# A change to a kernel

A Trainium2 kernel in raw Bass for eight cores. Each change is traced through the code before it is run; then its result is given, and at the end why.

## The inputs

From the reference program:

~~~python
kernel_name = 'mk_lm_tower_d2_tok_ids2048_r4_9e42ef'
~~~

The reference program's inputs, by name, type and shape, before any split over the cores:

~~~text
x: int32 [4, 512]
L0_tok_ts_w: float32 [129]
L0_tok_pos_w: float32 [1023]
L0_attn_wq_a: float32 [384, 512]
L0_attn_q_norm_w: float32 [384]
L0_attn_wq_b: float32 [3072, 384]
L0_attn_wkv_a: float32 [192, 512]
L0_attn_kv_norm_w: float32 [128]
L0_attn_wkv_b: float32 [4096, 128]
L0_attn_wo: float32 [512, 2048]
L0_ffn_w_gate_up: float32 [2816, 512]
L0_ffn_w_down: float32 [512, 1408]
L1_attn_wq: float32 [512, 512]
L1_attn_wk: float32 [512, 256]
L1_attn_wv: float32 [512, 256]
L1_attn_wo: float32 [512, 512]
L1_ffn_c_fc: float32 [512, 2048]
L1_ffn_c_proj: float32 [512, 2048]
~~~

## The kernel

This version passes the check below. Parts that the changes do not touch are left out, as marked.

~~~python
from contextlib import ExitStack
import numpy as np
import concourse.bass as bass
from concourse import mybir
F32 = mybir.dt.float32
F32R = mybir.dt.float32r
BF16 = mybir.dt.bfloat16
I32 = mybir.dt.int32
ALU = mybir.AluOpType
ACT = mybir.ActivationFunctionType
AX = mybir.AxisListType.X
P = 128
NCORES = 8
S = 512
D = 512
TT = S // P
NT = TT
KT = D // P
QT = TT // 2
NH = 16
# ... lines 21 to 32 left out
HD = 32
SCALE1 = float(HD) ** -0.5
# ... lines 35 to 41 left out
def constants(half):
# ... lines 43 to 54 left out
    inv = (1.0 / 10000.0 ** (np.arange(0, HD, 2, dtype=np.float32) / HD)).astype(np.float32)
    ang = (pos[:, None] * inv[None, :]).astype(np.float32)
    cos, sin = np.cos(ang), np.sin(ang)
    t = np.concatenate([np.repeat(cos, 2, 1), np.stack([-sin, sin], -1).reshape(S, HD)], 1)
    t = t.reshape(TT, P, 2 * HD)
    c[:, C_RK1:C_RK1 + TT * 2 * HD] = t.transpose(1, 0, 2).reshape(P, -1)
    t = t[QT * half:QT * (half + 1)] * SCALE1
    c[:, C_RQ1:C_RQ1 + QT * 2 * HD] = t.transpose(1, 0, 2).reshape(P, -1)
# ... lines 63 to 75 left out
def tower_kernel(nc, a, out):
    ctx = ExitStack()
    with ctx:
# ... lines 79 to 86 left out
        def flat(ap):
            return ap.rearrange("p a n -> p (a n)")
        PS = ctx.enter_context(nc.psum_tensor("PS", [P, 8, 512], F32))
        H = sb("H", [P, NT, D])
        CST = sb("CST", [P, C_N])
# ... lines 92 to 100 left out
        ident = CST[:, C_ID:C_ID + P]
# ... lines 102 to 112 left out
        def barrier(eng, clears=False):
# ... lines 114 to 126 left out
        FXN, HP, RA, RB = TOK, TOK[:, 0:QT, :], TOK[:, QT, :], TOK[:, QT + 1, :]
# ... lines 128 to 254 left out
        def e_pool(eng):
# ... lines 256 to 264 left out
            def rms(n):
                eng.wait_ge(ssq_ready, 2 * n + 2)
                eng.tensor_scalar(MSQ[:, n, :], SSQ[:, n, :], 1e-6, 1.0, ALU.add, ALU.mult).then_inc(msq_ready, 1)
# ... lines 268 to 285 left out
        def e_act(eng):
# ... lines 287 to 292 left out
            def weights(*heads):
                for h in heads:
# ... lines 295 to 298 left out
                    eng.activation(flat(WQKE[:, u, :, :]), PS[:, QK_BANK, 0:QLORA], ACT.Copy).then_inc(wqk_sb, 1)
                    eng.wait_ge(wvo_ps, h + 1)
                    eng.activation(head_out_weights(h), PS[:, VO_BANK, :], ACT.Copy, scale=KVW).then_inc(wvo_sb, 1)
            def xnt(n):
# ... lines 303 to 305 left out
                eng.activation(flat(XNT[:, n % 2, :, :]), PS[:, XT_BANK0, :], ACT.Copy).then_inc(xt_ready, 1)
# ... lines 307 to 312 left out
            def latents(n):
# ... lines 314 to 317 left out
                eng.activation(CN[:, n % 2, :], RAW_C, ACT.Copy, scale=RMS[:, n, 0:1]).then_inc(latent_ready, 1)
                eng.activation(QL[:, n % 2, :], RAW_Q, ACT.Copy, scale=RMS[:, n, 1:2]).then_inc(latent_ready, 1)
            def high(n):
                f = OPS[:, :, n * P:(n + 1) * P]
                eng.wait_ge(kt_ps, n + 1)
                eng.activation(f[:, KH, :], KP_TURNED, ACT.Copy).then_inc(hi_ready, 1)
                for k in range(QK):
                    eng.activation(f[:, QH + k, :], PS[:, TURN_BANK0, k * P:(k + 1) * P], ACT.Copy, scale=QNS[:, k:k + 1])\
                       .then_inc(hi_ready, 1)
                eng.activation(f[:, CH_, :], C_TURNED, ACT.Copy, scale=KVW).then_inc(hi_ready, 1)
                eng.activation(f[:, VH, :], CN[:, n % 2, :], ACT.Copy).then_inc(hi_ready, 1)
# ... lines 329 to 366 left out
        def e_dve(eng):
# ... lines 368 to 401 left out
            def add_pos(n):
# ... lines 403 to 405 left out
                eng.tensor_tensor(H[:, n, :], PS[:, n % 2, :], POSW[:, n * P:n * P + D], ALU.add).then_inc(h_ready, 1)
            def moments(n):
# ... lines 408 to 412 left out
                eng.tensor_scalar(LNS[:, LSQ, n:n + 1], MV[:, n, 1:2], 1e-5, None, ALU.add).then_inc(ln_var_ready, 1)
# ... lines 414 to 419 left out
            def rope_key(n):
# ... lines 421 to 431 left out
                for r in range(2):
                    eng.tensor_tensor(KP[:, u, r * ROPE:(r + 1) * ROPE], KR[:, u, 0, :], KR[:, u, 1, :],
                                      ALU.add).then_inc(kp_ready, 1)
# ... lines 435 to 463 left out
            eng.tensor_copy(IDB[:, :], ident).then_inc(s_pre, 1)
# ... lines 465 to 495 left out
        def e_pe(eng):
# ... lines 497 to 520 left out
            def xt(n):
# ... lines 522 to 526 left out
                for k in range(KT):
                    mm = eng.transpose(PS[:, XT_BANK0, k * P:(k + 1) * P], XN[:, n % 2, k * P:(k + 1) * P], ident)
# ... lines 529 to 542 left out
            def turn(n):
# ... lines 544 to 547 left out
                eng.transpose(KP_TURNED, KP[:, u, :], ident)
                eng.wait_ge(latent_ready, 2 * n + 2)
                eng.transpose(C_TURNED, CN[:, u, :], ident)
                for k in range(QK):
                    mm = eng.transpose(PS[:, TURN_BANK0, k * P:(k + 1) * P], QL[:, u, k * P:(k + 1) * P], ident)
# ... lines 553 to 706 left out
        def weight_round(eng, i):
            eng.wait_ge(fw_mul, i - NATURAL + 1)
            eng.tensor_scalar(piece_rows(i)[1], FW[:, i % RING, 0:ring_cols(i)], MAGIC, MAGIC, ALU.add, ALU.subtract)\
# ... lines 710 to 747 left out
        wqkv_loaded = sem("wqkv_loaded"); wo_loaded = sem("wo_loaded")
# ... lines 749 to 763 left out
        def mean_dve(eng):
            eng.wait_ge(mean_ps, 1)
            sums = PS[:, 4, 0:SUMS].rearrange("p (w i) -> p w i", w=2)
            eng.tensor_reduce(WSUM[:, :], sums, AX, ALU.add).then_inc(mean_ready, 1)
# ... lines 768 to 771 left out
        def piece_round(eng, i):
# ... lines 773 to 776 left out
            eng.tensor_scalar(w, w, WSC[:, scale:scale + 1], MAGIC, ALU.mult, ALU.add).then_inc(piece_rounded, 1)
# ... lines 778 to 781 left out
        def piece_out(eng, i):
            if i < PIECES // 2:
                q = CFQ[:, i // 2, (i % 2) * PIECE:(i % 2 + 1) * PIECE]
            else:
                k = 2 * (i - PIECES // 2)
                q = flat(CPQ[:, k:k + 2, :])
            eng.wait_ge(piece_clipped, i + 1)
            eng.activation(q, GW[:, i % GRING, :], ACT.Copy, bias=-MAGIC).then_inc(piece_used, 1)
# ... lines 790 to 817 left out
        def split_product(eng, out, lhs, rhs, start, stop, skip=False):
# ... lines 819 to 821 left out
        def rope(eng, j):
# ... lines 823 to 833 left out
            eng.tensor_tensor(QPF[:, :], QPF[:, :], QPC[:, :], ALU.add).then_inc(qp_sum, 1)
# ... lines 835 to 839 left out
        def rope_high(eng, j):
            eng.wait_ge(qp_sum, units_to(j))
            for e in range(2):
                eng.activation(rope_stack(j, e)[rows_of(e), :], QPF[rows_of(e), :], ACT.Copy).then_inc(qp_hi, 1)
# ... lines 844 to 952 left out
        def a_act(eng):
            def query_high(h, u):
                eng.wait_ge(qn_ps, h + 1)
                eng.activation(QNH[:, u, :], PS[:, QB, :], ACT.Copy).then_inc(qn_hi, 1)
            def turned_high(h, u, i):
                eng.wait_ge(pt_ps, h * 3 + i)
                if i == 1:
                    eng.activation(PTH[:, 0, 0:P], PS[:, PTB, 0:P], ACT.Copy)
                col = P if i == 1 else 0
                eng.activation(PTH[:, 0:i + 1, i * P:(i + 1) * P],
                               PS[:, PTB, col:col + (i + 1) * P].rearrange("p (k q) -> p k q", q=P), ACT.Copy).then_inc(pt_hi, 1)
# ... lines 964 to 970 left out
            def weights_high(h, u):
                eng.activation(VOH[:, u, :], head_out_weights(h), ACT.Copy).then_inc(vo_hi, 1)
            def out_high(h, u, part=None):
                q = out_part(part)
                eng.wait_ge(ot_ps, out_count(h, part))
                eng.activation(OTH[:, u, q], PS[:, QB, q], ACT.Copy).then_inc(ot_hi, 1)
# ... lines 977 to 1002 left out
        def a_pe(eng):
# ... lines 1004 to 1032 left out
            def turn(h, u, i):
# ... lines 1034 to 1036 left out
                if i == 1:
                    eng.transpose(PS[:, PTB, 0:P], PR[:, 0, 0:P], ident)
                col = P if i == 1 else 0
                for k in range(i + 1):
                    mm = eng.transpose(PS[:, PTB, col + k * P:col + (k + 1) * P], PR[:, i, k * P:(k + 1) * P], ident)
# ... lines 1042 to 1093 left out
        KC = KVH * HD
        KT1 = sb("KT1", [P, KVH, S], F32R)
        VB = sb("VB", [P, TT, KVH, HD + 1], F32)
        BXT = sb("BXT", [P, TT, KT, P], F32)
        QXT = sb("QXT", [P, QT, KT, P], F32)
# ... lines 1099 to 1104 left out
        STKK = sb("STKK", [P, KVH, 4, HD], F32R)
# ... lines 1106 to 1134 left out
        def rstd_pool(eng, n, moments, s_moments, s_v, s_rstd, rows=(LSQ, LRSTD, LNM)):
            sq, rs, nm = (LNS[:, r, n:n + 1] for r in rows)
            eng.wait_ge(s_moments, 2 * n + 2)
            eng.tensor_scalar(sq, moments[:, n, 1:2], 1e-5, 1.0, ALU.add, ALU.mult).then_inc(s_v, 1)
# ... lines 1139 to 1145 left out
        def attention_residual(eng, t):
            eng.wait_ge(w_done, t + 1)
            eng.tensor_tensor(H[:, t, :], PS[:, t, :], H[:, t, :], ALU.add).then_inc(res_done, 1)
            eng.wait_ge(res_done, t + 1)
            moments_dve(eng, t, H, STAT, MV, f_moments_ready)
        def fx_norm_pool(eng, n):
            eng.wait_ge(f_rstd_ready, n + 1)
            eng.tensor_scalar(FXN[:, n, :], H[:, n, :], LNS[:, LNM, n:n + 1], LNS[:, LRSTD, n:n + 1], ALU.add, ALU.mult)\
               .then_inc(f_normed, 1)
        def fx_round_pool(eng, n):
            eng.wait_ge(f_step_ready, 2 * n + 2)
            eng.tensor_scalar(FXN[:, n, :], FXN[:, n, :], LNS[:, LRX, n:n + 1], MAGIC, ALU.mult, ALU.add).then_inc(f_rounded, 1)
        def fx_act(eng, n):
            eng.wait_ge(f_turned_ps, n + 1)
            eng.activation(flat(FXT[:, n, :, :]), PS[:, 0, :], ACT.Copy, bias=-MAGIC).then_inc(f_turned, 1)
# ... lines 1161 to 1167 left out
        def fx_pe(eng, n):
# ... lines 1169 to 1171 left out
            for k in range(KT):
                mm = eng.transpose(PS[:, 0, k * P:(k + 1) * P], FXN[:, n, k * P:(k + 1) * P], ident)
# ... lines 1174 to 1177 left out
        def key_rotate_dve(eng, n):
# ... lines 1179 to 1181 left out
            src, c0 = PS[:, KEY_BANK[n], 0:KC], C_RK1 + n * 2 * HD
            cos = CST[:, c0:c0 + HD].unsqueeze(1).to_broadcast([P, KVH, HD])
            eng.tensor_tensor(KA[:, :].rearrange("p (h d) -> p h d", d=HD), src.rearrange("p (h d) -> p h d", d=HD),
                              cos, ALU.mult).then_inc(k_rotations, 1)
            x = src.rearrange("p (h d e) -> p h d e", d=HD // 2, e=2)
            y = KB[:, :].rearrange("p (h d e) -> p h d e", d=HD // 2, e=2)
            sn = CST[:, c0 + HD:c0 + 2 * HD].rearrange("p (d e) -> p d e", e=2)
            for e in range(2):
                eng.tensor_tensor(y[:, :, :, e], x[:, :, :, 1 - e],
                                  sn[:, :, e].unsqueeze(1).to_broadcast([P, KVH, HD // 2]), ALU.mult).then_inc(k_rotations, 1)
        def key_low_dve(eng, n):
            eng.wait_ge(k_high, n + 1)
            k = STKK[:, :, :, :].rearrange("p h (x y) d -> p h x y d", y=2)
            for x in range(2):
                eng.tensor_tensor(k[:, :, x, 1, :], KS[:, :].rearrange("p (h d) -> p h d", d=HD),
                                  k[:, :, x, 0, :].bitcast(F32), ALU.subtract).then_inc(k_low, 1)
        def own_tokens_dve(eng):
            own, other = CST[:, C_OWN:C_OWN + 1], CST[:, C_OWN + 1:C_OWN + 2]
            eng.wait_ge(k_turned, NT)
            eng.tensor_scalar(QXT[:, :, :, :], BXT[:, QT:, :, :], other, None, ALU.mult).then_inc(q_own_ready, 1)
            eng.wait_ge(q_own_ready, 1)
            eng.scalar_tensor_tensor(QXT[:, :, :, :], BXT[:, 0:QT, :, :], own, QXT[:, :, :, :], ALU.mult, ALU.add)\
               .then_inc(q_own_ready, 1)
        def key_sum_pool(eng, n):
# ... lines 1206 to 1208 left out
            eng.tensor_tensor(KS[:, :], KA[:, :], KB[:, :], ALU.add).then_inc(k_rotated, 1)
        def key_norm_pool(eng, n):
# ... lines 1211 to 1213 left out
            eng.tensor_scalar(BXN[:, n % 2, :], H[:, n, :], LNS[:, KNM, n:n + 1], LNS[:, KRSTD, n:n + 1],
                              ALU.add, ALU.mult).then_inc(k_normed, 1)
        def key_inputs_act(eng, n):
            eng.wait_ge(k_turned_ps, n + 1)
            eng.activation(flat(BXT[:, n, :, :]), PS[:, KEY_BANK[n], :], ACT.Copy).then_inc(k_turned, 1)
        def key_values_act(eng, n):
            eng.wait_ge(k_rotations, 3 * n + 3)
            eng.activation(VB[:, n, :, 0:HD], PS[:, KEY_BANK[n], KC:].rearrange("p (h d) -> p h d", d=HD), ACT.Copy).then_inc(k_values_ready, 1)
        def key_high_act(eng, n):
# ... lines 1223 to 1226 left out
            src = KS[:, :].rearrange("p (h d) -> p h d", d=HD)
            eng.activation(k[:, :, :, 0, :], src.unsqueeze(2).to_broadcast([P, KVH, 2, HD]), ACT.Copy).then_inc(k_high, 1)
        def key_turned_act(eng, n):
            for c in range(KVH // 4):
                eng.wait_ge(k_stack_ps, 2 * n + c + 1)
                eng.activation(KT1[:, 4 * c:4 * c + 4, n * P:(n + 1) * P],
                               PS[:, KTB[c], :].rearrange("p (g q) -> p g q", q=P), ACT.Copy).then_inc(k_stacked, 1)
        def key_inputs_pe(eng, n):
# ... lines 1235 to 1240 left out
            for k in range(KT):
                mm = eng.transpose(PS[:, KEY_BANK[n], k * P:(k + 1) * P], BXN[:, n % 2, k * P:(k + 1) * P], ident)
# ... lines 1243 to 1250 left out
        def key_turn_pe(eng, n):
# ... lines 1252 to 1255 left out
            for c in range(KVH // 4):
                for k in range(4):
                    mm = eng.transpose(PS[:, KTB[c], k * P:(k + 1) * P],
                                       STKK[:, 4 * c + k, :, :].rearrange("p x d -> p (x d)").bitcast(F32), ident)
# ... lines 1260 to 1266 left out
        def f_sync(eng):
            eng.dma_start(WB[:, :, :], a["wqkv"].rearrange("(k p) n -> p k n", p=P)).then_inc(wqkv_loaded, 16)
            eng.dma_start(WO1[:, :, :], a["wo1"].rearrange("(k p) n -> p k n", p=P)).then_inc(wo_loaded, 16)
            for i in range(GRING):
                piece_load(eng, i)
        def f_dve(eng):
# ... lines 1273 to 1284 left out
            def hidden(n, u):
# ... lines 1286 to 1296 left out
                eng.tensor_scalar(HR[:, u, :], HM[:, u, :], FS[:, u, V_RH:V_RH + 1], MAGIC, ALU.mult, ALU.add)\
                   .then_inc(f_hidden_rounded, 1)
            def residual(n, u):
                eng.wait_ge(f_down_ps, n + 1)
                eng.scalar_tensor_tensor(FO[:, :], PS[:, 7, :], FS[:, u, V_SH:V_SH + 1], SW[:, ROWS1:],
                                         ALU.mult, ALU.mult).then_inc(f_out_scaled, 1)
                eng.wait_ge(f_out_scaled, n + 1)
                eng.tensor_tensor(H[:, n, :], H[:, n, :], FO[:, :], ALU.add).then_inc(f_out_added, 1)
# ... lines 1305 to 1307 left out
            eng.memset(VB[:, :, :, HD:HD + 1], 1.0).then_inc(ones_ready, 1)
            eng.wait_ge(fw_rows, 32)
            fx_dve(eng, 2)
            def step(n, u, on):
# ... lines 1312 to 1320 left out
                if on(-2):
                    residual(n - 2, u)
                    key_moments_dve(eng, n - 2)
                if last:
                    residual(n - 1, 1 - u)
# ... lines 1326 to 1366 left out
        def f_act(eng):
# ... lines 1368 to 1374 left out
            def hidden_turned(n, u, *pieces):
                if n >= 2:
                    eng.wait_ge(f_down_ps, n - 1)
                for c in pieces:
                    k0, k1 = 4 * c, min(4 * c + 4, IT)
                    eng.wait_ge(f_hidden_ps, HTURNS * n + c + 1)
                    eng.activation(flat(HT[:, u, k0:k1, :]), PS[:, HT_BANK[c], 0:(k1 - k0) * P], ACT.Copy, bias=-MAGIC)\
# ... lines 1382 to 1411 left out
        def f_pe(eng):
# ... lines 1413 to 1417 left out
                    eng.wait_ge(res_done, 3 + k)
                else:
                    eng.wait_ge(f_up_scaled, k - 1)
                for k in range(KT):
                    eng.matmul(PS[:, 1 + 2 * s, 0:w], FXT[:, n, k, :], W1Q[:, k, c0:c0 + w], start=(k == 0), stop=(k == KT - 1))
                    mm = eng.matmul(PS[:, 2 + 2 * s, 0:w], FXT[:, n, k, :], W1Q[:, k, INTER + c0:INTER + c0 + w],
                                    start=(k == 0), stop=(k == KT - 1))
                mm.then_inc(f_up_ps, 1)
            def turn(n, u, *pieces):
                eng.wait_ge(f_hidden_rounded, n + 1)
                if n >= 2:
                    eng.wait_ge(k_stacked, 2)
                for c in pieces:
                    if c == 2:
                        eng.wait_ge(f_hidden_turned, HTURNS * n + 1)
                    elif n:
                        eng.wait_ge(f_hidden_turned, HTURNS * n)
                    for k in range(4 * c, min(4 * c + 4, IT)):
                        mm = eng.transpose(PS[:, HT_BANK[c], k % 4 * P:(k % 4 + 1) * P], HR[:, u, k * P:(k + 1) * P], ident)
                    mm.then_inc(f_hidden_ps, 1)
            def down(n, u):
                if n:
                    eng.wait_ge(f_out_scaled, n)
                for k in range(IT):
                    if k % 4 == 0:
                        eng.wait_ge(f_hidden_turned, HTURNS * n + k // 4 + 1)
                    mm = eng.matmul(PS[:, 7, :], HT[:, u, k, :], W2Q[:, k, :], start=(k == 0), stop=(k == IT - 1))
                mm.then_inc(f_down_ps, 1)
            fx_pe(eng, 0)
            def step(n, u, on):
                last = n == NT
                if on(0):
                    eng.wait_ge(f_turned, n + 1)
                    up(n, u, 0)
                if n == 0:
                    fx_pe(eng, 1)
                if n == 1:
                    fx_pe(eng, 2)
                if on(-2):
                    turn(n - 2, u, 2)
                    down(n - 2, u)
                if last:
                    turn(n - 1, 1 - u, 0, 1, 2)
                    down(n - 1, 1 - u)
                if on(0):
                    up(n, u, 1)
                if n == 1:
                    fx_pe(eng, 3)
                if on(-3):
                    key_turn_pe(eng, n - 3)
                if on(0):
                    up(n, u, 2)
                if on(-2):
                    key_inputs_pe(eng, n - 2)
                    key_products_pe(eng, n - 2)
                if on(-1) and not last:
                    turn(n - 1, 1 - u, 0, 1)
            pipeline(step, 1)
        early_stack.close()
        arena_f.close()
        CFQ = sb("CFQ", [P, KT, FF], F32R)
        CPQ = sb("CPQ", [P, FF // P, D], BF16)
        with ExitStack() as ar:
            RS = sb("RS", [P, QT, D], F32, ar)
            AO, AOT = RS, QXT
            STK = sb("STK", [P, NH, 4, HD], F32R, ar)
            QT1 = sb("QT1", [P, NH, QT * P], F32R, ar)
            NM1 = sb("NM1", [P, 3, 2], F32, ar)
            PE1 = sb("PE1", [P, 3, 2, S], F32, ar)
            PT1 = sb("PT1", [P, 3, 2, S], F32, ar)
            RS1 = sb("RS1", [P, 2, 2], F32, ar)
        own_rows_ready = sem("own_rows_ready"); b_rotations = sem("b_rotations"); b_rotated = sem("b_rotated")
        b_high = sem("b_high"); b_low = sem("b_low")
        b_stack_ps = sem("b_stack_ps"); b_stacked = sem("b_stacked"); b_scores_ps = sem("b_scores_ps")
        b_max_ready = sem("b_max_ready"); b_exp_ready = sem("b_exp_ready")
        b_turned_ps = sem("b_turned_ps"); b_turned0 = sem("b_turned0"); b_turned1 = sem("b_turned1")
        b_values_ps = sem("b_values_ps"); b_recip_ready = sem("b_recip_ready"); b_out_ready = sem("b_out_ready")
        b_out_ps = sem("b_out_ps"); b_out_turned = sem("b_out_turned"); b_project_ps = sem("b_project_ps")
        b_residual_added = sem("b_residual_added")
        UN = NH // 2 * QT
# ... lines 1498 to 1505 stand in the diff
            for i in range(GRING, PIECES):
                piece_load(eng, i)
        def b_pool(eng):
            key_sum_pool(eng, 2)
            piece_round(eng, 0)
            key_sum_pool(eng, 3)
            piece_round(eng, 1)
            for i in range(2, PIECES):
                piece_round(eng, i)
        def b_dve(eng):
            def rotate(t):
                eng.wait_ge(q_products_ps, t + 1)
                if t:
                    eng.wait_ge(b_rotated, t)
                src, c0 = PS[:, 1 + t, :], C_RQ1 + t * 2 * HD
                cos = CST[:, c0:c0 + HD].unsqueeze(1).to_broadcast([P, NH, HD])
                eng.tensor_tensor(RA.rearrange("p (h d) -> p h d", d=HD), src.rearrange("p (h d) -> p h d", d=HD),
                                  cos, ALU.mult).then_inc(b_rotations, 1)
                x = src.rearrange("p (h d e) -> p h d e", d=HD // 2, e=2)
                y = RB.rearrange("p (h d e) -> p h d e", d=HD // 2, e=2)
                sn = CST[:, c0 + HD:c0 + 2 * HD].rearrange("p (d e) -> p d e", e=2)
                for e in range(2):
                    eng.tensor_tensor(y[:, :, :, e], x[:, :, :, 1 - e],
                                      sn[:, :, e].unsqueeze(1).to_broadcast([P, NH, HD // 2]), ALU.mult).then_inc(b_rotations, 1)
            def query_sum(t):
                eng.wait_ge(b_rotations, 3 * t + 3)
                eng.tensor_tensor(RS[:, t, :], RA, RB, ALU.add).then_inc(b_rotated, 1)
            def low(t, g):
                eng.wait_ge(b_high, 2 * t + g + 1)
                h = slice(g * NH // 2, (g + 1) * NH // 2)
                r = RS[:, t, :].rearrange("p (h d) -> p h d", d=HD)[:, h, :]
                eng.tensor_tensor(STK[:, h, 2:4, :], r.unsqueeze(2).to_broadcast([P, NH // 2, 2, HD]),
                                  STK[:, h, 0:2, :].bitcast(F32), ALU.subtract).then_inc(b_low, 1)
            def own_rows():
                eng.wait_ge(own_rows_ready, 1)
                eng.scalar_tensor_tensor(HP, H[:, QT:, :], CST[:, C_OWN + 1:C_OWN + 2], HP, ALU.mult, ALU.add)\
                   .then_inc(own_rows_ready, 1)
            key_rotate_dve(eng, 2)
            own_tokens_dve(eng)
            mean_dve(eng)
            key_low_dve(eng, 2)
            key_rotate_dve(eng, 3)
            own_rows()
            key_low_dve(eng, 3)
            rotate(0)
            query_sum(0)
            low(0, 0)
            low(0, 1)
            rotate(1)
            query_sum(1)
            low(1, 0)
            def top(m):
                eng.wait_ge(b_scores_ps, m + 1)
                if m >= 3:
                    eng.wait_ge(b_exp_ready, 2 * m - 4)
                eng.tensor_reduce(NM1[:, m % 3, :], PS[:, 2 * (m % 2):2 * (m % 2) + 2, :], AX, ALU.max, negate=True)\
                   .then_inc(b_max_ready, 1)
# ... lines 1563 to 1569 stand in the diff
                eng.tensor_tensor(AO[:, t, c:c + 2 * HD].rearrange("p (r d) -> p r d", d=HD), o[:, :, 0:HD],
                                  RS1[:, m % 2, :].unsqueeze(2).to_broadcast([P, 2, HD]), ALU.mult).then_inc(b_out_ready, 1)
            def turned(m):
                eng.wait_ge(b_turned_ps, m + 1)
                if m >= 3:
                    eng.wait_ge(b_values_ps, m - 2)
                eng.tensor_copy(PT1[:, m % 3, 0, :], PS[:, 4, :]).then_inc(b_turned0, 1)
            for m in range(UN + LN):
                if m < UN:
                    top(m)
                if m == 0:
                    low(1, 1)
                if LT <= m < UN + LT:
                    turned(m - LT)
                if 1 <= m <= PIECES:
# ... lines 1585 to 1590 stand in the diff
                if t:
                    eng.wait_ge(b_stack_ps, QCHUNKS * (t - 1) + QCHUNKS // 2 * (g + 1))
                h = slice(g * NH // 2, (g + 1) * NH // 2)
                r = RS[:, t, :].rearrange("p (h d) -> p h d", d=HD)[:, h, :]
                eng.activation(STK[:, h, 0:2, :], r.unsqueeze(2).to_broadcast([P, NH // 2, 2, HD]), ACT.Copy).then_inc(b_high, 1)
            def stacks(t, g):
                for c in range(QCHUNKS // 2 * g, QCHUNKS // 2 * (g + 1)):
                    i = QCHUNKS * t + c
                    eng.wait_ge(b_stack_ps, i + 1)
                    eng.activation(QT1[:, 4 * c:4 * c + 4, t * P:(t + 1) * P],
                                   PS[:, stack_bank(i), :].rearrange("p (g q) -> p g q", q=P), ACT.Copy).then_inc(b_stacked, 1)
            key_inputs_act(eng, 3)
            eng.activation(HP, H[:, 0:QT, :], ACT.Copy, scale=CST[:, C_OWN:C_OWN + 1]).then_inc(own_rows_ready, 1)
            key_values_act(eng, 2)
            key_high_act(eng, 2)
            key_turned_act(eng, 2)
            key_values_act(eng, 3)
            key_high_act(eng, 3)
            key_turned_act(eng, 3)
            high(0, 0)
            high(0, 1)
            stacks(0, 0)
            high(1, 0)
            stacks(0, 1)
            high(1, 1)
            def exps(m):
                eng.wait_ge(b_max_ready, m + 1)
                if m >= 3:
                    eng.wait_ge(b_turned_ps, m - 2)
                for r in range(2):
                    eng.activation(PE1[:, m % 3, r, :], PS[:, 2 * (m % 2) + r, :], ACT.Exp,
                                   bias=NM1[:, m % 3, r:r + 1]).then_inc(b_exp_ready, 1)
            def turned(m):
                eng.wait_ge(b_turned_ps, m + 1)
# ... lines 1625 to 1630 stand in the diff
                if m < UN:
# ... lines 1632 to 1647 stand in the diff
                    i = QCHUNKS * t + c
                    if c % (QCHUNKS // 2) == 0:
                        eng.wait_ge(b_low, i // (QCHUNKS // 2) + 1)
                    if i >= 3:
                        eng.wait_ge(b_stacked, i - 2 if i < QCHUNKS + 2 else i - 1)
                    for k in range(4):
                        mm = eng.transpose(PS[:, stack_bank(i), k * P:(k + 1) * P],
                                           STK[:, 4 * c + k, :, :].rearrange("p x d -> p (x d)").bitcast(F32), ident)
                    mm.then_inc(b_stack_ps, 1)
            key_inputs_pe(eng, 3)
            mean_pe(eng)
            key_products_pe(eng, 3)
            key_turn_pe(eng, 2)
            query_products_pe(eng, 0)
            key_turn_pe(eng, 3)
            query_products_pe(eng, 1)
            eng.wait_ge(k_stacked, 2 * NT)
            stacks(0, 0)
            stacks(0, 1)
            eng.wait_ge(k_rotations, 3 * NT)
            eng.wait_ge(k_values_ready, NT)
            eng.wait_ge(mean_ready, 1)
            def scores(m):
                t, hp = divmod(m, NH // 2)
                if m >= 2:
                    eng.wait_ge(b_exp_ready, 2 * m - 2)
                else:
                    eng.wait_ge(b_rotations, 3 * m + 3)
                eng.wait_ge(b_stacked, QCHUNKS * t + hp // 2 + 1)
                for r in range(2):
                    mm = eng.matmul(PS[:, 2 * (m % 2) + r, :], QT1[:, 2 * hp + r, t * P:(t + 1) * P],
                                    KT1[:, hp, :], start=True, stop=True)
                mm.then_inc(b_scores_ps, 1)
            def turn(m):
                eng.wait_ge(b_exp_ready, 2 * m + 2)
                if m >= 1:
                    eng.wait_ge(b_turned0, m)
                    eng.wait_ge(b_turned1, m)
                else:
                    eng.wait_ge(b_stacked, QCHUNKS)
                for r in range(2):
                    for c in range(TT):
                        mm = eng.transpose(PS[:, 4 + r, c * P:(c + 1) * P], PE1[:, m % 3, r, c * P:(c + 1) * P], ident)
                mm.then_inc(b_turned_ps, 1)
            def values(m):
                t, hp = divmod(m, NH // 2)
                eng.wait_ge(b_turned0, m + 1)
                eng.wait_ge(b_turned1, m + 1)
                if m >= 2:
                    eng.wait_ge(b_out_ready, m - 1)
                else:
# ... lines 1699 to 1709 stand in the diff
                    turn(m - LT)
                if 1 <= m <= 2:
# ... lines 1712 to 1724 stand in the diff
            GST = sb("GST", [P, QT, 6], F32, ar)
            GMV = sb("GMV", [P, QT, 2], F32, ar)
            GXN = sb("GXN", [P, QT, D], F32, ar)
            GXH = sb("GXH", [P, QT, D], F32R, ar)
            GXL = sb("GXL", [P, QT, D], F32R, ar)
            GV = sb("GV", [P, QT, 8], F32, ar)
            GPK = sb("GPK", [P, QT, CHUNKS], F32, ar)
            GR1 = sb("GR1", [P, QT, FF], F32, ar)
            GQ = sb("GQ", [P, QT, FF], BF16, ar)
            GT = sb("GT", [P, QT, FK, P], BF16, ar)
        g_moments_ready = sem("g_moments_ready")
        g_var_ready = sem("g_var_ready"); g_rstd_ready = sem("g_rstd_ready"); g_normed = sem("g_normed")
        g_turned_ps = sem("g_turned_ps"); g_high = sem("g_high")
        g_low = sem("g_low"); g_up_ps = sem("g_up_ps"); g_relu_ready = sem("g_relu_ready")
        g_peak_ready = sem("g_peak_ready"); g_max_ready = sem("g_max_ready"); g_scale_ready = sem("g_scale_ready")
        g_square_ready = sem("g_square_ready")
        g_steps_ready = sem("g_steps_ready"); g_steps_ps = sem("g_steps_ps"); g_down_ps = sem("g_down_ps")
        g_out_added = sem("g_out_added"); g_scale_parts = sem("g_scale_parts")
        g_steps_turned = [sem("g_tc0"), sem("g_tc1")]
        XT_BANK, TURN_BANK, PROJ_BANK = (0, 5), (5, 6), (7, 0)
# ... lines 1745 to 1753 stand in the diff
            def norm(n):
                eng.wait_ge(g_rstd_ready, n + 1)
                eng.tensor_scalar(GXN[:, n, :], prow(n), GMV[:, n, 0:1], LNS[:, LRSTD, n:n + 1],
                                  ALU.subtract, ALU.mult).then_inc(g_normed, 1)
            def low(n):
                eng.wait_ge(g_high, n + 1)
                eng.tensor_tensor(GXL[:, n, :], PS[:, XT_BANK[n], :], GXH[:, n, :].bitcast(F32), ALU.subtract).then_inc(g_low, 1)
            def peak(n, c):
                eng.wait_ge(g_relu_ready, CHUNKS * n + c + 1)
                eng.tensor_reduce(GPK[:, n, c:c + 1], GR1[:, n, c * 512:(c + 1) * 512], AX, ALU.max).then_inc(g_peak_ready, 1)
                if c == CHUNKS - 1:
                    eng.wait_ge(g_peak_ready, CHUNKS * (n + 1))
                    eng.tensor_reduce(GV[:, n, V_AM:V_AM + 1], GPK[:, n, :], AX, ALU.max).then_inc(g_max_ready, 1)
            def rounded(n, c):
                eng.wait_ge(g_square_ready, CHUNKS * n + c + 1)
                q = slice(c * 512, (c + 1) * 512)
                eng.tensor_scalar(GQ[:, n, q], GR1[:, n, q], MAGIC, MAGIC, ALU.add, ALU.subtract).then_inc(g_steps_ready, 1)
            def turned(c):
                eng.wait_ge(g_steps_ps, CHUNKS + c + 1)
                dst, src = turned_copy(1, c)
                eng.tensor_copy(dst, src).then_inc(g_steps_turned[1], 1)
            def fin(n):
                eng.wait_ge(g_scale_parts, 4 * n + 4)
# ... lines 1777 to 1786 stand in the diff
            low(1)
            for c in range(CHUNKS):
                peak(0, c)
            peak(1, 0)
            rounded(0, 0)
            peak(1, 1)
            rounded(0, 1)
            rounded(0, 2)
            peak(1, 2)
            rounded(0, 3)
            peak(1, 3)
            rounded(1, 0)
            for c in range(1, CHUNKS):
                rounded(1, c)
                turned(c - 1)
            turned(CHUNKS - 1)
            fin(0)
            fin(1)
        def g_pool(eng):
            def token_scales(n):
                v = GV[:, n, :]
                eng.wait_ge(g_max_ready, n + 1)
                eng.tensor_tensor(v[:, V_AM:V_AM + 1], v[:, V_AM:V_AM + 1], v[:, V_AM:V_AM + 1], ALU.mult).then_inc(g_scale_parts, 1)
                eng.wait_ge(g_scale_parts, n * 4 + 1)
                eng.tensor_scalar(v[:, V_AM:V_AM + 1], v[:, V_AM:V_AM + 1], 1e-5, None, ALU.max).then_inc(g_scale_parts, 1)
                eng.wait_ge(g_scale_parts, n * 4 + 2)
                eng.tensor_scalar(v[:, V_AM:V_AM + 1], v[:, V_AM:V_AM + 1], 1.0 / 255.0, 1.0, ALU.mult, ALU.mult)\
                   .then_inc(g_scale_parts, 1)
                eng.wait_ge(g_scale_parts, n * 4 + 3)
                eng.tensor_tensor(v[:, G_C:G_C + 1], v[:, V_AM:V_AM + 1], NHALF[:, 0:1], ALU.pow).then_inc(g_scale_ready, 1)
                eng.tensor_tensor(v[:, G_ST:G_ST + 1], v[:, V_AM:V_AM + 1], WSC[:, 1:2], ALU.mult).then_inc(g_scale_parts, 1)
            for n in range(QT):
                rstd_pool(eng, n, GMV, g_moments_ready, g_var_ready, g_rstd_ready)
            for n in range(QT):
                token_scales(n)
        def g_act(eng):
            def high(n):
                eng.wait_ge(g_turned_ps, n + 1)
                eng.activation(GXH[:, n, :], PS[:, XT_BANK[n], :], ACT.Copy).then_inc(g_high, 1)
            def relu(n, c):
                eng.wait_ge(g_up_ps, CHUNKS * n + c + 1)
                eng.activation(GR1[:, n, c * 512:(c + 1) * 512], PS[:, 1 + c, :], ACT.Relu, scale=WSC[:, 0:1])\
                   .then_inc(g_relu_ready, 1)
            def squared(n, c):
                eng.wait_ge(g_scale_ready, n + 1)
                r = GR1[:, n, c * 512:(c + 1) * 512]
                eng.activation(r, r, ACT.Square, scale=GV[:, n, G_C:G_C + 1]).then_inc(g_square_ready, 1)
            def turned(c):
                eng.wait_ge(g_steps_ps, c + 1)
                dst, src = turned_copy(0, c)
                eng.activation(dst, src, ACT.Copy).then_inc(g_steps_turned[0], 1)
            high(0)
            relu(0, 0)
            high(1)
            for c in range(1, CHUNKS):
                relu(0, c)
            relu(1, 0)
            squared(0, 0)
            squared(0, 1)
            relu(1, 1)
            squared(0, 2)
            squared(0, 3)
            relu(1, 2)
            turned(0)
            turned(1)
            relu(1, 3)
            turned(2)
            turned(3)
            for c in range(CHUNKS):
                squared(1, c)
        def g_pe(eng):
            def xt(n):
                eng.wait_ge(g_normed, n + 1)
                for k in range(KT):
                    mm = eng.transpose(PS[:, XT_BANK[n], k * P:(k + 1) * P], GXN[:, n, k * P:(k + 1) * P], ident)
                mm.then_inc(g_turned_ps, 1)
            def up(n, c):
                if n:
                    eng.wait_ge(g_relu_ready, c + 1)
                elif 1 + c == OUT_BANK[1]:
                    eng.wait_ge(b_residual_added, 2)
# ... lines 1868 to 1873 left out
            def turn(n, c):
# ... lines 1875 to 1878 left out
                else:
                    eng.wait_ge(g_low, QT)
# ... lines 1881 to 1884 left out
            def proj(n, c):
                eng.wait_ge(g_steps_turned[n], c + 1)
                if n == 0 and c == 0:
                    eng.wait_ge(b_residual_added, 1)
# ... lines 1889 to 1892 left out
            out_product(eng, 1)
# ... lines 1894 to 1903 left out
            for n in range(QT):
# ... lines 1905 to 1913 left out
        def _(eng):
# ... lines 1915 to 1923 left out
            for t in range(QT):
                eng.wait_ge(g_out_added, t + 1)
                eng.dma_start(out[t * P:(t + 1) * P, :], prow(t)).then_inc(s_out, 16)
            eng.wait_ge(s_out, 16 * QT)
# ... lines 1928 to 1993 left out
    for core in range(NCORES):
# ... lines 1995 to 2001 left out
def kernel(**inputs):
# ... lines 2003 to 2009 left out
    out = nc.dram_tensor("out_0", (QT * P, D), F32, kind="ExternalOutput").ap()
# ... lines 2011 to 2015 left out
~~~

## The check

Each version is built for the chip and then run in the instruction-level simulator with its race detector on. The run must end, and the outputs must be finite and agree with the reference within bounds. A version can fail by a data race, a semaphore race, a deadlock, NaN or inf, wrong values, a read of memory that it has not written, or a refusal by the build. The simulator fills memory that was never written with NaN and refuses most reads of bytes that still belong to an earlier tile.

## Change 1, to the kernel above

~~~diff
--- before.py
+++ after.py
@@ -1498,8 +1498,11 @@
         def prow(n):
             return HP[:, n, :]
         LT, LV, LN = 2, 3, 4
-        OUT_BANK = (7, 4)
+        OUT_BANK, OUT_TURNED = (7, 4), (7, 5)
         QCHUNKS = NH // 4
+        TURN0_AT = UN - 3
+        def value_col(m):
+            return m % 2 * 2 * P
         def stack_bank(i):
             return 5 + i % 3 if i < QCHUNKS else 6 + i % 2
         def b_sync(eng):
@@ -1563,7 +1566,7 @@
             def norm_out(m):
                 t, hp = divmod(m, NH // 2)
                 eng.wait_ge(b_values_ps, m + 1)
-                o = PS[:, 6 + m % 2, 0:2 * (HD + 1)].rearrange("p (r d) -> p r d", d=HD + 1)
+                o = PS[:, 6, value_col(m):value_col(m) + 2 * (HD + 1)].rearrange("p (r d) -> p r d", d=HD + 1)
                 eng.reciprocal(RS1[:, m % 2, :], o[:, :, HD]).then_inc(b_recip_ready, 1)
                 eng.wait_ge(b_recip_ready, m + 1)
                 c = 2 * hp * HD
@@ -1585,6 +1588,7 @@
                     piece_cut(eng, m - 1)
                 if m >= LN:
                     norm_out(m - LN)
+            residual(eng, 0)
         def b_act(eng):
             def high(t, g):
                 eng.wait_ge(b_rotated, t + 1)
@@ -1625,6 +1629,9 @@
                 if m >= 3:
                     eng.wait_ge(b_values_ps, m - 2)
                 eng.activation(PT1[:, m % 3, 1, :], PS[:, 5, :], ACT.Copy).then_inc(b_turned1, 1)
+            def out_copy(t):
+                eng.wait_ge(b_out_ps, t + 1)
+                eng.activation(flat(AOT[:, t, :, :]), PS[:, OUT_TURNED[t], :], ACT.Copy).then_inc(b_out_turned, 1)
             for m in range(UN + LT):
                 if m >= LT:
                     turned(m - LT)
@@ -1632,16 +1639,19 @@
                     exps(m)
                 if m < 2:
                     stacks(1, m)
+                if m == TURN0_AT + 1:
+                    out_copy(0)
                 if 2 <= m < PIECES + 2:
                     piece_out(eng, m - 2)
-            for t in range(QT):
-                eng.wait_ge(b_out_ps, t + 1)
-                eng.activation(flat(AOT[:, t % 2, :, :]), PS[:, 4 + t, :], ACT.Copy).then_inc(b_out_turned, 1)
+            out_copy(1)
         def out_product(eng, t):
             eng.wait_ge(b_out_turned, t + 1)
             for k in range(KT):
                 mm = eng.matmul(PS[:, OUT_BANK[t], :], AOT[:, t, k, :], WO1[:, k, :], start=(k == 0), stop=(k == KT - 1))
             mm.then_inc(b_project_ps, 1)
+        def residual(eng, t):
+            eng.wait_ge(b_project_ps, t + 1)
+            eng.tensor_tensor(prow(t), PS[:, OUT_BANK[t], :], prow(t), ALU.add).then_inc(b_residual_added, 1)
         def b_pe(eng):
             def stacks(t, g):
                 for c in range(QCHUNKS // 2 * g, QCHUNKS // 2 * (g + 1)):
@@ -1699,11 +1709,18 @@
                     eng.wait_ge(b_stacked, QT * QCHUNKS)
                 for r in range(2):
                     for c in range(TT):
-                        mm = eng.matmul(PS[:, 6 + m % 2, r * (HD + 1):(r + 1) * (HD + 1)],
+                        mm = eng.matmul(PS[:, 6, value_col(m) + r * (HD + 1):value_col(m) + (r + 1) * (HD + 1)],
                                         PT1[:, m % 3, r, c * P:(c + 1) * P], VB[:, c, hp, :],
                                         start=(c == 0), stop=(c == TT - 1))
                 mm.then_inc(b_values_ps, 1)
+            def out_turn(t):
+                eng.wait_ge(b_out_ready, NH // 2 * (t + 1))
+                for k in range(KT):
+                    mm = eng.transpose(PS[:, OUT_TURNED[t], k * P:(k + 1) * P], AO[:, t, k * P:(k + 1) * P], ident)
+                mm.then_inc(b_out_ps, 1)
             for m in range(UN + LV):
+                if m == UN:
+                    out_product(eng, 0)
                 if m < UN:
                     scores(m)
                 if LT <= m < UN + LT:
@@ -1712,13 +1729,11 @@
                     stacks(1, m - 1)
                 if m >= LV:
                     values(m - LV)
-            for t in range(QT):
-                eng.wait_ge(b_out_ready, NH // 2 * (t + 1))
-                for k in range(KT):
-                    mm = eng.transpose(PS[:, 4 + t, k * P:(k + 1) * P], AO[:, t, k * P:(k + 1) * P], ident)
-                mm.then_inc(b_out_ps, 1)
-            eng.wait_ge(wo_loaded, 16)
-            out_product(eng, 0)
+                if m == TURN0_AT:
+                    out_turn(0)
+                if m == UN - 1:
+                    eng.wait_ge(wo_loaded, 16)
+            out_turn(1)
         FK = FF // P
         CHUNKS = FF // 512
         with ExitStack() as ar:
@@ -1745,9 +1760,6 @@
         def turned_copy(n, c):
             return (flat(GT[:, n, 4 * c:4 * c + 4, :]), PS[:, TURN_BANK[c % 2], 0:256].bitcast(BF16))
         def g_dve(eng):
-            def residual(t):
-                eng.wait_ge(b_project_ps, t + 1)
-                eng.tensor_tensor(prow(t), PS[:, OUT_BANK[t], :], prow(t), ALU.add).then_inc(b_residual_added, 1)
             def moments(t):
                 eng.wait_ge(b_residual_added, t + 1)
                 moments_dve(eng, t, HP, GST, GMV, g_moments_ready)
@@ -1777,10 +1789,9 @@
                 eng.wait_ge(g_down_ps, n + 1)
                 eng.scalar_tensor_tensor(prow(n), PS[:, PROJ_BANK[n], :], GV[:, n, G_ST:G_ST + 1], prow(n), ALU.mult, ALU.add)\
                    .then_inc(g_out_added, 1)
-            residual(0)
             moments(0)
             norm(0)
-            residual(1)
+            residual(eng, 1)
             low(0)
             moments(1)
             norm(1)
~~~

### Trace

1. Hunks in order.
   - Hunk 1: adds `OUT_TURNED = (7, 5)`, `TURN0_AT = UN - 3` and `value_col(m)`, which is 0 or 256.
   - Hunk 2: `norm_out` reads PSUM bank 6 at `value_col(m)` for every m, instead of bank `6 + m % 2`.
   - Hunk 3: `residual(eng, 0)` goes to the end of `b_dve`.
   - Hunk 4: `out_copy(t)` is added on ACT, reading `OUT_TURNED[t]` and incrementing `b_out_turned`.
   - Hunk 5: `out_copy(0)` runs at ACT trip `TURN0_AT + 1` and `out_copy(1)` after the loop. A shared `residual` is defined.
   - Hunk 6: `values` writes bank 6 at `value_col(m)`. `out_turn` is added, and `out_product(eng, 0)` runs at m == UN.
   - Hunk 7: `out_turn(0)` runs at PE trip `TURN0_AT`, the `wo_loaded` wait at UN - 1, and `out_turn(1)` after the loop.
   - Hunks 8 and 9: the local `residual` leaves `g_dve`, which now calls only `residual(eng, 1)`.

2. Constants. `UN = NH // 2 * QT` = 16, LT = 2, LV = 3, LN = 4, TURN0_AT = 13, QCHUNKS = 4. The PE loop runs m = 0..18, DVE 0..19, ACT 0..17.

3. Does the early turn of token tile 0 wait for all its data? `out_turn(0)` waits `b_out_ready` >= 8, which is norm_out(0..7). norm_out(7) is in DVE trip 11 and needs values(7), from PE trip 10. Ahead of it on DVE stand top(11) and turned(9), fed by PE trip 11. PE reaches the wait in trip 13, so no cycle forms there. AO[:, 0] takes the heads of m = 0..7 only, so its rows are complete.

4. Is bank 7 free at trip 13? `stack_bank(i)` gives 5, 6, 7, 5 for i = 0..3 and 6, 7, 6, 7 for i = 4..7. values(0) in PE trip 3 waits `b_stacked` >= `QT * QCHUNKS` = 8, so ACT has read every stack. `values` no longer names bank 7, and the stack drain count closes this one.

5. The chain on bank 7: `out_turn(0)` increments `b_out_ps` to 1, and `out_copy(0)` in ACT trip 14 waits for 1 and increments `b_out_turned`. `out_product(eng, 0)` in PE trip 16 waits for 1 before overwriting bank 7. ACT trip 14 first needs turned(12), fed by PE trip 14, and exps(14), fed by scores(14). Neither needs PE trip 16, so no deadlock arises. WO1 is awaited at trip 15, ahead of the product. DVE's `residual(eng, 0)` waits `b_project_ps` >= 1.

6. The chain for t = 1: `out_turn(1)` writes bank 5, last read by ACT's turned(15). values(15) in PE trip 18 waits `b_turned1` >= 16, so that read is over. `out_product(eng, 1)` writes bank 4, whose last DVE read is covered by `b_turned0` >= 16. `out_turn(1)` waits `b_out_ready` >= 16, reached in DVE trip 19 before `residual(eng, 0)`. These hold.

7. Does `residual` resolve as a name and stay in count? It is defined in `tower_kernel`, and the one in `f_dve` is local. The block calls are not printed. `b_residual_added` still counts t = 0 then t = 1 on DVE, and `moments(0)` waits for 1. The operands are one PSUM input, one SBUF input and an SBUF output, which VectorE allows.

8. Now the value bank. Even m writes bank 6, columns 0..65; odd m writes columns 256..321. Do `start=True` matmuls damage the other half? The Trainium skill's PSUM page says that such a matmul clears written-bits over the bank, not data. The r = 0 group finishes before r = 1 starts, and the previous m's groups are complete. Sums and stored bytes survive.

9. Are the engines kept apart on bank 6? `values(m)` has `eng.wait_ge(b_out_ready, m - 1)` for m >= 2, which covers norm_out(0..m-2). norm_out(m-1) is not covered. With alternating banks that sufficed, because norm_out(m-1) read the other bank. Now `o = PS[:, 6, value_col(m):...]` puts it in the bank being written.

10. First trips. values(0) is in PE trip 3 and brings `b_values_ps` to 1. In trip 4 come scores(4), turn(2) and values(1). values(1) waits `b_turned0` >= 2, `b_turned1` >= 2 and `b_stacked` >= 8. No wait mentions `b_out_ready`. norm_out(0) in DVE trip 4 waits `b_values_ps` >= 1 and then reads bank 6 twice, by `reciprocal` and by `tensor_tensor`. Nothing orders values(1)'s writes to bank 6, columns 256 onward, against those reads.

11. Could another semaphore order them indirectly? Take middle trip 10. PE does scores(10), turn(8), values(7). scores(10) needs `b_exp_ready` >= 18, so exps(8), so top(8). turn(8) and values(7) need at most `b_turned0` >= 8, which is DVE's turned(7) in DVE trip 9. norm_out(6) is in DVE trip 10, after turned(8), so none of these implies it. values(7) waits `b_out_ready` >= 6, which is norm_out(5). In the other direction, norm_out(6) needs only `b_values_ps` >= 7, that is values(6), and turned(8) needs `b_turned_ps` >= 9, that is turn(8). turn(8) is issued just before values(7), so its completion says nothing about values(7). Both directions stay open.

12. Last trip: values(15) in PE trip 18 waits `b_out_ready` >= 14, and norm_out(14) in DVE trip 18 needs `b_values_ps` >= 15. Again unordered. The pair is open for every m from 1 to 15.

13. Do disjoint columns excuse it? By the Trainium skill's PSUM page, a TensorE write and a VectorE read on one bank and quadrant at once are a collision even at different columns, so the guard must be by bank. Both accesses span all 128 partitions. `key_values_act`, with `eng.wait_ge(k_rotations, 3 * n + 3)`, even orders an ACT read after DVE reads of different columns in the bank. Timing may spread the accesses in one run: DVE has the `turned` copy before `norm_out`. That is schedule, not order.

14. Do later reuses of bank 6 add anything? `TURN_BANK = (5, 6)` is written by `turn`, whose printed wait `eng.wait_ge(g_low, QT)` follows all DVE `norm_out` work. Its other branch is left out.

15. Weighing. The early out-turn, product and residual chains close by their counts. The fault is the merge of both value slots into bank 6 with the wait still at two units back: values(m) and norm_out(m-1) touch one bank with no order, first at m = 1. The forecast is a PSUM bank conflict reported by the race check. The remaining doubt is whether the check counts disjoint columns of one bank.

Verdict before the run: it fails with a data race (chance of passing: 12 in 100).

### Result

The version failed with a data race.

~~~text
PsumBankConflict: PSUM bank conflict (core 0): DVE READ(PS) and the earlier PE WRITE(PS) both use PSUM bank 6, partitions 0-31, and nothing orders them: the earlier instruction is PE instruction #2093 and engine DVE is only synchronized with PE instructions through #2085.
Prior Instruction I-6170 :  PE Matmult out=[dt.float32@PS_set+3361:[[4096, 128], [1, 33]]] in=[dt.float32@VB_set+825:[[1056, 128], [1, 33]], dt.float32@PT1_set+1920:[[3072, 128], [1, 128]]] start_tensor_calc=False stop_tensor_calc=True tile_size=(128, 128) tile_position=(0, 0)  update:S[b_values_ps]++1
Current Instruction I-3239 : DVE Reciprocal wait:S[b_values_ps]>=1 out=[dt.float32@RS1_set:[[4, 128], [1, 2]]] in=[dt.float32@PS_set+3104:[[4096, 128], [33, 2]]]  update:S[b_recip_ready]++1
~~~

## Trying a fix

Steps 9 to 12 found it: column 3361 is `values(1)`, r = 1, in bank 6; column 3104 is `norm_out(0)`'s reciprocal; #2093 is eight matmuls past #2085. `values(m)` needs `b_out_ready` >= m. The early `residual(eng, 0)` no longer comes after `out_turn(1)`'s reads of `AO`, but the barrier before `g_dve` still covers them.

~~~diff
--- before.py
+++ after.py
@@ -1590,4 +1590,5 @@
                     norm_out(m - LN)
             residual(eng, 0)
+            eng.wait_ge(b_out_ps, QT)
         def b_act(eng):
             def high(t, g):
@@ -1704,6 +1705,6 @@
                 eng.wait_ge(b_turned0, m + 1)
                 eng.wait_ge(b_turned1, m + 1)
-                if m >= 2:
-                    eng.wait_ge(b_out_ready, m - 1)
+                if m >= 1:
+                    eng.wait_ge(b_out_ready, m)
                 else:
                     eng.wait_ge(b_stacked, QT * QCHUNKS)
~~~

`norm_out(m-1)` and `values(m)` share trip m + 3; DVE's needs there, `scores(m+3)` and `turn(m+1)`, precede `values(m)` on PE, so no cycle forms. `values(0)` keeps the stack wait. `GXN` likely reuses the bytes of `AO`; the barrier before `g_dve` already puts `norm(0)` behind `out_turn(1)`, so the second wait is only a precaution; `out_turn(1)` needs only `norm_out(15)`, already issued. The left-out piece waits and arena layout are the remaining risk. Chance of passing: 88 in 100.

The patched version passed the check.

The pass confirms that `b_out_ready` >= m for `values(m)` closes the bank 6 conflict without a deadlock; no chip ran it. This cures the fault and keeps the early turn, product and residual. It gives up overlap of `values(m)` with `norm_out(m-1)`. The `b_out_ps` wait was not tested alone, rests on a guess about arena layout and is more order than needed.

## Why change 1 failed

The deciding rule is bank by quadrant, whatever the columns; the Trainium skill's PSUM page gives it with measurements on trn2. Before the change, `6 + m % 2` put neighbouring units in different banks, and the two-back wait covered reuse of the same bank. A chip would be exposed whenever the two accesses overlap in time: an error status and possibly wrong reads (not run).

The trace in hindsight. The forecast before the first run was right by the real cause. Step 9 decided it, with "norm_out(m-1) is not covered"; steps 10 to 12 showed that no other semaphore supplies the order, and these deciding steps hold.

The doubt of step 15, whether disjoint columns of one bank count, is settled: the check objects. Step 14 rests partly on left-out lines, since the body of `turn` in `g_pe` is not fully printed.

The failing run stopped before it could test the output-turn chains of steps 3 to 6. The patched version keeps their banks and passed, with a stricter `b_out_ready` wait and an added `b_out_ps` wait. Its pass therefore does not show that those chains were enough without the added waits. The trace follows them through PSUM and does not ask about later SBUF writes.

To carry over. When a change packs two alternating PSUM slots into one bank, recheck every wait by bank and quadrant, not by column: a wait that trails two units no longer keeps the PE write apart from the previous unit's read.
